# Moving the split-input staging, the FFN fills, the identity matrix and the Square scratch to other memory and other steps

A Trainium2 kernel in raw Bass, reviewed for correctness before it was run.

## The reference

~~~python
import numpy as np
import jax
import jax.numpy as jnp
def _softmax(x, axis=-1):
    return jax.nn.softmax(x, axis=axis)
def _gelu(x):
    return jax.nn.gelu(x, approximate=True)
def _silu(x):
    return jax.nn.silu(x)
def _sigmoid(x):
    return jax.nn.sigmoid(x)
def _layernorm(x, axis=-1, eps=1e-05):
    m = jnp.mean(x, axis=axis, keepdims=True)
    v = jnp.var(x, axis=axis, keepdims=True)
    return (x - m) / jnp.sqrt(v + eps)
def _scatter_add(tgt, idx, src, axis=0):
    return tgt.at[idx].add(src)
def _segment_sum(src, seg, n):
    return jax.ops.segment_sum(src, seg, n)
kernel_name = 'mk_recurrent_d1_jaxref_r4_8a5df0'
def setup_inputs(seed: int=0):
    np.random.seed(seed)
    _w = jnp.asarray
    def _L0_attn_setup():
        import jax, jax.numpy as jnp
        import numpy as np
        import math
        H = 16
        KV = 8
        D = 128
        HID = 512
        LAYER_IDX = 1
        LAMBDA_INIT = 0.8 - 0.6 * math.exp(-0.3 * LAYER_IDX)
        EPS = 1e-05
        key = jax.random.key(seed)
        ks = jax.random.split(key, 8)
        B, S = (2, 512)
        op_size = H * D + 2 * KV * D
        return {'hidden_states': jax.random.normal(ks[0], (B, S, HID), jnp.float32), 'Wqkv_w': jax.random.normal(ks[1], (op_size, HID), jnp.float32) * 0.02, 'Wqkv_b': jnp.zeros((op_size,), jnp.float32), 'lambda_q1': jax.random.normal(ks[2], (D,), jnp.float32) * 0.1, 'lambda_k1': jax.random.normal(ks[3], (D,), jnp.float32) * 0.1, 'lambda_q2': jax.random.normal(ks[4], (D,), jnp.float32) * 0.1, 'lambda_k2': jax.random.normal(ks[5], (D,), jnp.float32) * 0.1, 'subln_w': jnp.ones((2 * D,), jnp.float32), 'out_w': jax.random.normal(ks[6], (HID, H * D), jnp.float32) * 0.02, 'out_b': jnp.zeros((HID,), jnp.float32)}
    _L0_attn_in = _L0_attn_setup()
    def _L0_ffn_setup():
        import jax, jax.numpy as jnp
        import numpy as np
        BLOCK = 32
        FP4_MAX = 6.0
        FP4_EMAX = 2.0
        def _quant_dequant_mxfp4(x):
            shape = x.shape
            xb = x.reshape(*shape[:-1], shape[-1] // BLOCK, BLOCK)
            amax = jnp.max(jnp.abs(xb), axis=-1, keepdims=True)
            exp = jnp.floor(jnp.log2(jnp.maximum(amax, jnp.finfo(x.dtype).tiny))) - FP4_EMAX
            scale = jnp.where(amax > 0, jnp.exp2(exp), jnp.ones_like(amax))
            q = jnp.clip(xb / scale, -FP4_MAX, FP4_MAX)
            aq = jnp.abs(q)
            lsb = jnp.where(aq < 2.0, 0.5, jnp.where(aq < 4.0, 1.0, 2.0))
            qr = jnp.round(q / lsb) * lsb
            return (qr * scale).reshape(shape)
        key = jax.random.key(seed)
        k1, k2, k3 = jax.random.split(key, 3)
        B, S, K, N = (4, 512, 512, 512)
        inp = jax.random.normal(k1, (B, S, K), dtype=jnp.float32)
        weight = jax.random.normal(k2, (N, K), dtype=jnp.float32) * (1.0 / np.sqrt(K))
        bias = jax.random.normal(k3, (N,), dtype=jnp.float32) * 0.02
        return {'input': inp, 'weight': weight, 'bias': bias}
    _L0_ffn_in = _L0_ffn_setup()
    _d = {'L0_attn_hidden_states': _L0_attn_in['hidden_states'], 'L0_attn_Wqkv_w': _L0_attn_in['Wqkv_w'], 'L0_attn_Wqkv_b': _L0_attn_in['Wqkv_b'], 'L0_attn_lambda_q1': _L0_attn_in['lambda_q1'], 'L0_attn_lambda_k1': _L0_attn_in['lambda_k1'], 'L0_attn_lambda_q2': _L0_attn_in['lambda_q2'], 'L0_attn_lambda_k2': _L0_attn_in['lambda_k2'], 'L0_attn_subln_w': _L0_attn_in['subln_w'], 'L0_attn_out_w': _L0_attn_in['out_w'], 'L0_attn_out_b': _L0_attn_in['out_b'], 'L0_ffn_weight': _L0_ffn_in['weight'], 'L0_ffn_bias': _L0_ffn_in['bias']}
    _x0 = _d['L0_attn_hidden_states']
    _d['L0_attn_hidden_states'] = jax.random.normal(jax.random.fold_in(jax.random.key(seed), 1), (8, 512, 512), dtype=_x0.dtype)
    del _x0
    return _d
def reference(L0_attn_hidden_states, L0_attn_Wqkv_w, L0_attn_Wqkv_b, L0_attn_lambda_q1, L0_attn_lambda_k1, L0_attn_lambda_q2, L0_attn_lambda_k2, L0_attn_subln_w, L0_attn_out_w, L0_attn_out_b, L0_ffn_weight, L0_ffn_bias):
    def _L0_attn_ref(hidden_states, Wqkv_w, Wqkv_b, lambda_q1, lambda_k1, lambda_q2, lambda_k2, subln_w, out_w, out_b):
        import jax, jax.numpy as jnp
        import numpy as np
        import math
        H = 16
        KV = 8
        D = 128
        HID = 512
        LAYER_IDX = 1
        LAMBDA_INIT = 0.8 - 0.6 * math.exp(-0.3 * LAYER_IDX)
        EPS = 1e-05
        B, S, _ = hidden_states.shape
        qkv = hidden_states @ Wqkv_w.T + Wqkv_b
        q, k, v = jnp.split(qkv, [H * D, H * D + KV * D], axis=-1)
        q = q.reshape(B, S, H // 2, 2, D)
        k = k.reshape(B, S, KV // 2, 2, D)
        v = v.reshape(B, S, KV // 2, 2 * D)
        rep = H // KV
        k = jnp.repeat(k, rep, axis=2)
        v = jnp.repeat(v, rep, axis=2)
        scale = D ** (-0.5)
        causal = jnp.tril(jnp.ones((S, S), bool))
        neg = jnp.finfo(jnp.float32).min
        def attn_map(qi, ki):
            s = jnp.einsum('bqhd,bkhd->bhqk', qi, ki) * scale
            s = jnp.where(causal, s, neg)
            return jax.nn.softmax(s, axis=-1)
        p1 = attn_map(q[:, :, :, 0], k[:, :, :, 0])
        p2 = attn_map(q[:, :, :, 1], k[:, :, :, 1])
        lam1 = jnp.exp(jnp.sum(lambda_q1 * lambda_k1))
        lam2 = jnp.exp(jnp.sum(lambda_q2 * lambda_k2))
        lam = lam1 - lam2 + LAMBDA_INIT
        p = p1 - lam * p2
        o = jnp.einsum('bhqk,bkhe->bqhe', p, v)
        rms = jax.lax.rsqrt(jnp.mean(o * o, axis=-1, keepdims=True) + EPS)
        o = o * rms * subln_w
        o = o * (1.0 - LAMBDA_INIT)
        o = o.reshape(B, S, H * D)
        return o @ out_w.T + out_b
    def _L0_ffn_ref(input, weight, bias):
        import jax, jax.numpy as jnp
        import numpy as np
        BLOCK = 32
        FP4_MAX = 6.0
        FP4_EMAX = 2.0
        def _quant_dequant_mxfp4(x):
            shape = x.shape
            xb = x.reshape(*shape[:-1], shape[-1] // BLOCK, BLOCK)
            amax = jnp.max(jnp.abs(xb), axis=-1, keepdims=True)
            exp = jnp.floor(jnp.log2(jnp.maximum(amax, jnp.finfo(x.dtype).tiny))) - FP4_EMAX
            scale = jnp.where(amax > 0, jnp.exp2(exp), jnp.ones_like(amax))
            q = jnp.clip(xb / scale, -FP4_MAX, FP4_MAX)
            aq = jnp.abs(q)
            lsb = jnp.where(aq < 2.0, 0.5, jnp.where(aq < 4.0, 1.0, 2.0))
            qr = jnp.round(q / lsb) * lsb
            return (qr * scale).reshape(shape)
        orig_shape = input.shape
        a = _quant_dequant_mxfp4(input.reshape(-1, orig_shape[-1]))
        w = _quant_dequant_mxfp4(weight)
        out = jnp.einsum('mk,nk->mn', a, w) + bias
        return out.reshape(*orig_shape[:-1], weight.shape[0])
    x = L0_attn_hidden_states
    xn = _layernorm(x, axis=-1)
    s = _L0_attn_ref(xn, L0_attn_Wqkv_w, L0_attn_Wqkv_b, L0_attn_lambda_q1, L0_attn_lambda_k1, L0_attn_lambda_q2, L0_attn_lambda_k2, L0_attn_subln_w, L0_attn_out_w, L0_attn_out_b)
    g = _silu(_L0_ffn_ref(xn, L0_ffn_weight, L0_ffn_bias))
    x = x + s * g
    return x
_drawn_inputs = setup_inputs
def setup_inputs(seed=0):
    import zlib
    import numpy as np
    out = dict(_drawn_inputs(seed))
    spreads = {'L0_attn_Wqkv_b': (0.0, 0.1), 'L0_attn_subln_w': (1.0, 0.2), 'L0_attn_out_b': (0.0, 0.1)}
    factors = {'L0_attn_lambda_k1': 7.845, 'L0_attn_lambda_q2': 8.0, 'L0_ffn_bias': 8.0}
    for name, (base, spread) in spreads.items():
        noise = np.random.default_rng([zlib.crc32(name.encode()), seed]).standard_normal(out[name].shape)
        drawn = base * np.exp(spread * noise) if base else spread * noise
        out[name] = jnp.asarray(drawn.astype(out[name].dtype))
    for name, factor in factors.items():
        out[name] = (out[name] * factor).astype(out[name].dtype)
    return out
~~~

## The kernel before

This version passed the check below.

Parts that the change does not touch are left out, as marked.

~~~python
import math
from collections import namedtuple
from contextlib import ExitStack
import concourse.bass as bass
from concourse import mybir
F32 = mybir.dt.float32
F16 = mybir.dt.float16
BF16 = mybir.dt.bfloat16
I32 = mybir.dt.int32
ALU = mybir.AluOpType
ACT = mybir.ActivationFunctionType
AX = mybir.AxisListType
MAX_REDUCE = bass.bass_isa.ReduceOp.max
P = 128
B, S, HID = 8, 512, 512
NT = S // P
NC = HID // P
G = 4
CH = 4096
D = 128
E = 2 * D
QC, KC, VC = 0, 16, 24
OC = 16
STEPS = 8
NS = G * STEPS
LAYER = 1
LAMBDA_INIT = 0.8 - 0.6 * math.exp(-0.3 * LAYER)
EPS = 1e-5
HID_ROOT = math.sqrt(HID) * 1.001
EXP_MASK = 0x7F800000
X_SCALE = 16.0
ON_SCALE = 2.0 ** 11
SQ_SCALE = 2.0 ** -4 / ON_SCALE
MASKED = -2.0 ** 126
BIG = 2.0 ** 127
AHEAD = 2
PH = 4 - AHEAD
ROUND = (22 << 23) + (1 << 22)
QUANT = 6
QLINKS = 5
W_STEP = 5
X_STEP = 5
FFN_STEP = 10
QUANT_AT = {(s + ds, slot): [(k + a, op) for a, op in ops] for s, k in ((1, 0), (3, 2)) for ds, slot, ops in (
    (0, "maxima", [(0, 0), (0, 1), (0, 2), (0, 3)]),
    (0, "projected", [(0, 4), (0, 5), (1, 0), (1, 1), (1, 2), (1, 3)]),
    (1, "projected", [(1, 4), (1, 5)]))}
NORM_AT = {7: range(NT)}
PROJ_AT = tuple(range(STEPS))
PROJ = [("k", 0), ("k", 1), ("q", 0), ("q", 1), ("q", 2), ("q", 3), ("v", 0), ("v", 1)]
LAST_PIECES = [[(0, 1), (1, 2), (2, 3), (3, 4), (4, 6), (6, 9), (9, 12), (12, 16)], [(0, 16)]]
LAST_STEP = 3 * STEPS - 2
def schedule(has_prev, has_next):
    steps = [[] for _ in range(NS)]
    for g in (1, 2, 3):
        at = (None, PROJ_AT, PROJ_AT[:6] + (7, 8), (0, 1, 1, 2, 3, 3, 4, 5))[g]
        for s, (kind, j) in zip(at, PROJ):
            steps[(g - 1) * STEPS + s].append((kind, g, j))
    for k in range(NT):
        if has_prev:
            steps[2 * k + 1].append(("out", 0, k))
        steps[FFN_STEP + k].append(("ffn", 0, k))
    if has_next:
        last = 3 * STEPS
        for s, (kind, j) in zip(PROJ_AT, PROJ):
            steps[last + s].append((kind, 0, j))
    else:
        pieces = [(k, p) for k in range(NT - 2) for p in range(len(LAST_PIECES[k]))]
        for s, (k, p) in enumerate(pieces):
            steps[LAST_STEP + s].insert(0, ("last", p, k))
    return steps
PROLOGUE = [(kind, 0, j) for kind, j in PROJ]
X_SPLIT = {15: 0, 17: 1, 18: 2, 19: 3}
X_TURN = {21: (0, 1), 22: (2, 3)}
Fill = namedtuple("Fill", "kind g j n hi v ffn gate out bank prev")
def plan():
    n = hi = v = ffn = 0
    used, held, bank = [-1, -1], None, 1
    rows = []
    for b in range(-1, B):
        steps = schedule(b > 0, b < B - 1) if b >= 0 else [PROLOGUE]
        for step in steps:
            row = []
            for kind, g, j in step:
                gate = 4 * b + j
                out = 4 * b + (j if kind == "last" else j - NT)
                bank = held if kind == "last" and g else 1 - (bank if held is None else held)
                row.append(Fill(kind, g, j, n, hi, v, ffn, gate, out, bank, used[bank]))
                if kind == "last":
                    held = bank if LAST_PIECES[j][g][1] < OC else None
                used[bank] = n
                n += 1
                hi += kind in ("q", "k")
                v += kind == "v"
                ffn += kind == "ffn"
            rows.append(row)
    end = []
# ... lines 98 to 103 left out
FIRST, PLAN, END = plan()
assert len(FIRST) % 2 == 0
NSTEPS = B * NS
def place(n):
    return n // NS, n % NS // STEPS, n % STEPS, (n % STEPS // 2 + 1) * P
def fill_of(kind, b, g, j):
    rows = [FIRST, *PLAN]
    lo = max(0, b * NS + 1 - (NS // 4 if g == 0 and kind in ("q", "k", "v") else 0))
    for row in rows[lo:lo + NS + NS // 4]:
        for f in row:
# ... lines 114 to 116 left out
WB = 2 * NC * G
OB = OC * HID // 512
SETUP_BANKS = 4
def setup_order():
    order = [("w", n) for n in range(8)]
    i = 0
    for n in range(8, WB):
        order.append(("w", n))
        if n % 3 == 2 and n >= 14:
            order.append(("fill", i))
            i += 1
    return order + [("fill", m) for m in range(i, len(PROLOGUE))] + [("scores", 0)] + [("o", n) for n in range(OB)] \
        + [("ahead", 0)]
def build(nc, x_d, wqkv_d, bqkv_d, lq1_d, lk1_d, lq2_d, lk2_d, sub_d, ow_d, ob_d, fw_d, fb_d, out_d):
# ... lines 131 to 133 left out
    with ctx:
        def sb(name, shape, dt):
            return ctx.enter_context(nc.sbuf_tensor(name, shape, dt))
        def sem(name):
            return ctx.enter_context(nc.semaphore(name))
        wqkv = sb("wqkv", [P, 2, NC, CH], F16)
        wout = sb("wout", [P, 2, OC, HID], F16)
        wffn = sb("wffn", [P, NC, HID], BF16)
        xT = sb("xT", [P, 2, NC, S], F16)
        heads = sb("heads", [P, 8192], F32)
        qkv = sb("qkv", [P, 8192], F32)
        oT = heads[:].bitcast(F16).rearrange("p (c s t) -> p c s t", s=2, c=OC)
        qkv16 = qkv[:].bitcast(F16).rearrange("p (u n) -> p u n", u=2)
        qT = [qkv16[:, u, 0:4096].rearrange("p (s c t) -> p s c t", s=2, c=4) for u in range(2)]
        kT = [qkv16[:, u, 4096:6144].rearrange("p (s c t) -> p s c t", s=2, c=2) for u in range(2)]
        vv = [qkv16[:, u, 6144:8192].rearrange("p (s k e) -> p s k e", s=2, k=NT) for u in range(2)]
        xin = sb("xin", [P, NT, HID], F32)
        aq = sb("aq", [P, NT, HID], BF16)
        gate = sb("gate", [P, NT, HID], F32)
        pp = sb("pp", [P, S], F32)
        ph = sb("ph", [P, PH, 2 * S], F16)
        pT = sb("pT", [P, AHEAD, 2 * NT, P], F16)
        on = sb("on", [P, 2, 2, 2, P], F16)
        junk = sb("junk", [P, E], BF16)
        v32 = sb("v32", [P, 2, E], F32)
        res = sb("res", [P, HID], F32)
        xres = sb("xres", [P, HID], F32)
        ident = sb("ident", [P, P], F32)
        mask = sb("mask", [P, S], BF16)
        vbias = sb("vbias", [P, G, E], F32)
        obias = sb("obias", [P, HID], F32)
        fbias = sb("fbias", [P, HID], F32)
        bnat = v32[0:34, 0, 0:P]
        lam4, lam2 = pp, v32[:, 1, :]
        t2 = v32[:].rearrange("p a e -> p (a e)")
        aqT = [t[:].bitcast(BF16)[:, u * HID:(u + 1) * HID].rearrange("p (a t) -> p a t", a=NC)
               for t in (xres, res) for u in range(2)]
        xh = [t[:].bitcast(F16).rearrange("p (s h) -> p s h", s=2) for t in (res, xres)]
        xh += [aq[:, 2 * u:2 * u + 2, :].bitcast(F16) for u in range(2)]
        spare = pT[:, 1, :, :].rearrange("p c t -> p (c t)").bitcast(F32)
        bT = spare[:, 0:34]
        babs, bgrp, bound = [spare[:, 64 + 32 * t:96 + 32 * t].rearrange("p (g c) -> p g c", g=G) for t in range(3)]
        amax = sb("amax", [P, G, 8], F32)
        scl = sb("scl", [P, G, 8], F32)
        bsc = sb("bsc", [P, G, 8], F32)
        ssc = sb("ssc", [P, 16], F32)
        small = sb("small", [P, 64], F32)
        neglam, sigma, cout = small[:, 0:1], small[:, 1:2], small[:, 2:3]
        eg = small[:, 4:8]
        subs = small[:, 8:10]
        minushalf = small[:, 10:11]
        eps = small[:, 11:12]
        apart = small[:, 40:41]
        half = small[:, 41:42]
        root_hid = small[:, 42:43]
        one = small[:, 43:44]
        minusone = small[:, 44:45]
        oamax = small[:, 12:20]
        lamv = small[:, 24:32]
        otmp = small[:, 32:40]
        ebias = sb("ebias", [P, 2, 2], F32)
        psum_l = sb("psum_l", [P, 6, 2], F32)
        recip = sb("recip", [P, 1], F32)
        var = sb("var", [P, 1], F32)
        coef = sb("coef", [P, 2], F32)
        sumsq = sb("sumsq", [P, 2], F32)
        norm = sb("norm", [P, 6, 2], F32)
        stats = sb("stats", [P, NT, 6], F32)
        mv = sb("mv", [P, NT, 2], F32)
        rstd = sb("rstd", [P, NT, 3], F32)
        am = sb("am", [P, 3, 16], F32)
        ps = ctx.enter_context(nc.psum_tensor("ps", [P, 8, 512], F32))
        fbank = [ps[:, 0, :], ps[:, 1, :]]
        sc_ps = [ps[:, 2:4, :], ps[:, 4:6, :]]
        o_ps = [ps[:, 6, 0:E], ps[:, 7, 0:E]]
        ld_small = sem("ld_small")
        ld_lam = sem("ld_lam")
        ld_bias = sem("ld_bias")
        ld_w = [sem(f"ld_w{n}") for n in range(16)]
        ld_ow = [sem(f"ld_ow{n}") for n in range(8)]
        ld_fw = sem("ld_fw")
        ld_x = sem("ld_x")
        ld_res = sem("ld_res")
        res_free = sem("res_free")
        consts = sem("consts")
        su_link = sem("su_link")
        su_pool = sem("su_pool")
        su_sq = sem("su_sq")
        su_req = sem("su_req")
        su_red = sem("su_red")
        su_scale = sem("su_scale")
        su_exp = sem("su_exp")
        su_bT = sem("su_bT")
        su_pe = sem("su_pe")
        su_hi = sem("su_hi")
        su_free = sem("su_free")
        scores_done = sem("scores_done")
# ... lines 231 to 245 left out
        oT_done = [sem(f"oT_done{h}") for h in range(2)]
        fill_done = sem("fill_done")
        fill_hi = sem("fill_hi")
        fill_free = sem("fill_free")
# ... lines 250 to 273 left out
        def wait(eng, s, value):
            if isinstance(value, int) and value <= 0:
                return
            eng.wait_ge(s, value)
        def slot(kind, n):
            t = n if kind == "w" else n + 4
            base = qkv if t < 8 else heads
            return base[:, (t % 8) * 1024:(t % 8 + 1) * 1024].rearrange("p (a n) -> p a n", a=2)
        def setup_bank(m):
            return ps[:, 4 + m % SETUP_BANKS, :]
        def tile_chunk(n):
# ... lines 285 to 293 left out
        def _(sp):
# ... lines 295 to 309 left out
            def transpose_x(n):
                k = n % NT
                sp.wait_ge(xh_lo, n + 1)
                sp.dma_start_transpose(xT[:, :, :, k * P:(k + 1) * P].rearrange("p s a t -> p (s a) t"),
                                       xh[k].rearrange("p s h -> p (s h)")).then_inc(xT_done[k], 16)
            for k in range(NT):
                transpose_x(k)
            for n in range(4, 16):
                load_w(n)
            sp.dma_start(gate[:], fw_d.rearrange("(k p) h -> p k h", p=P)).then_inc(ld_fw, 16)
            for n in range(8):
                sp.wait_ge(su_sq, n // 4 + 2)
                sp.wait_ge(su_pe, 2 * (n + 5))
                nb, half = n // 2, n % 2
                sp.dma_start(slot("o", n), ow_d[nb * P:(nb + 1) * P, half * 1024:(half + 1) * 1024]
                             .rearrange("p (a n) -> p a n", a=2)).then_inc(ld_ow[n], 16)
            def transpose_p(n):
                w = place(n)[3]
                wait(sp, ph_lo, n + 1)
                wait(sp, pv_done, n - AHEAD + 1)
                sp.dma_start_transpose(pT[:, n % AHEAD, 0:2 * w // P, :], ph[:, n % PH, 0:2 * w])\
                  .then_inc(pT_done[n % AHEAD], 16)
            def transpose_o(n):
                b, g, r, _ = place(n)
                i, h = r // 2, r % 2
                wait(sp, on_lo, n + 1)
                if b and g == 0:
                    sp.wait_ge(fill_done, fill_of("out", b, 0, i) + 1)
                c = 4 * g + 2 * h
                sp.dma_start_transpose(oT[:, c:c + 2, :, i * P:(i + 1) * P].rearrange("p c s t -> p (c s) t"),
                                       on[:, h].rearrange("p c s t -> p (c s t)")).then_inc(oT_done[h], 16)
            def residual(b, k):
                sp.dma_start(xres[:], x_v[b, :, k, :]).then_inc(ld_res, 16)
            def store(b, k):
                sp.wait_ge(summed, b * NT + k + 1)
                sp.dma_start(out_v[b, :, k, :], res[:]).then_inc(res_free, 16)
            for n in range(AHEAD - 1):
                transpose_p(n)
            for n in range(NSTEPS):
                b, s = n // NS, n % NS
                if n + AHEAD - 1 < NSTEPS:
                    transpose_p(n + AHEAD - 1)
                if n == NSTEPS - 1:
                    store(b, 0)
                    residual(b, 1)
                if s == X_STEP and b + 1 < B:
                    sp.wait_ge(q_done, b * NT + 2 * NT if b else NT)
                    sp.dma_start(xin[:], x_v[b + 1]).then_inc(ld_x, 16)
                if b == 0 and W_STEP < s <= W_STEP + NT:
                    k = s - W_STEP - 1
                    sp.wait_ge(q_done, NT + k + 1)
                    sp.dma_start_transpose(wffn[:, :, k * P:(k + 1) * P], gate[:, k, :].bitcast(BF16)[:, 0:HID])\
                      .then_inc(wT_done, 16)
                for k in X_TURN.get(s, ()) if b + 1 < B else ():
                    sp.wait_ge(fill_done, fill_of("v", b, G - 1, k // 2) + 1)
                    transpose_x((b + 1) * NT + k)
                if s == 0 and b:
                    sp.wait_ge(xT_done[1], 16 * (b + 1))
                    residual(b - 1, 0)
                if b and s in (3, 5, 7, 9):
                    store(b - 1, (s - 3) // 2)
                    if s < 9:
                        residual(b - 1, (s - 1) // 2)
                if b == B - 1 and s == LAST_STEP:
                    residual(b, 0)
                for k in {FFN_STEP - 1: (0, 1), FFN_STEP: (2, 3)}.get(s, ()):
                    if k == 0:
                        sp.wait_ge(q_done, (b + 1) * NT + (NT if b else 0))
                    if k == 2:
                        sp.wait_ge(res_free, 16 + 16 * b * NT)
                    sp.dma_start_transpose(aqT[k], aq[:, k, :]).then_inc(aT_done[k], 16)
                if b and s < STEPS and s % 2:
                    continue
                if b and 0 < s <= STEPS:
                    transpose_o(n - 2)
                if n:
                    transpose_o(n - 1)
            transpose_o(NSTEPS - 1)
            for k in range(1, NT):
                if k > 1:
                    residual(B - 1, k)
                store(B - 1, k)
            sp.wait_ge(res_free, 16 + 16 * B * NT)
        @block.tensor
        def _(pe):
            mm, tr = nc.tensor.matmul, nc.tensor.transpose
            def split3(out, pairs, start=True, stop=True):
                n = len(pairs)
                for j, ((ah, al), (bh, bl)) in enumerate(pairs):
                    mm(out, ah, bh, start=start and j == 0, stop=False)
                    mm(out, ah, bl, start=False, stop=False)
                    last = mm(out, al, bh, start=False, stop=stop and j == n - 1)
                return last
            def fill(f):
                kind, g, j = f.kind, f.g, f.j
                wait(pe, fill_free, f.prev + 1)
# ... lines 406 to 422 left out
                else:
# ... lines 424 to 432 left out
                    if end == OC:
                        for h in range(2):
                            pe.wait_ge(oT_done[h], 16 * (heads_in + (G - 1) * NT))
                        last = split3(bank, pairs[OC - 4:], start=False)
                last.then_inc(fill_done, 1)
            def scores(n):
                b, g, r, w = place(n)
                i, h = r // 2, r % 2
                if r < 2 and n >= 2:
                    pe.wait_ge(fill_free, fill_of("q", b, g, 2 * h + 1) + 1)
                wait(pe, ph_lo, n - 1)
                for m in range(2):
# ... lines 445 to 452 left out
            def attend(n):
# ... lines 454 to 459 left out
                v = vv[g % 2]
                split3(o_ps[u], [((pT[:, t, k, :], pT[:, t, i + 1 + k, :]), (v[:, 0, k, :], v[:, 1, k, :]))
                                 for k in range(i + 1)]).then_inc(pv_done, 1)
            pe.wait_ge(consts, 10)
            pe.wait_ge(ld_small, 32)
            tr(ps[:, 7, 0:34], bnat, ident[0:34, 0:34]).then_inc(su_bT, 1)
            pe.wait_ge(su_link, 1)
            for kind, n in setup_order():
                if kind == "fill":
                    if n == 0:
                        for k in range(NT):
                            pe.wait_ge(xT_done[k], 16)
                        pe.wait_ge(su_free, 8)
                    fill(FIRST[n])
                    continue
                if kind == "scores":
                    pe.wait_ge(fill_free, len(PROLOGUE) - 4)
                    scores(0)
                    continue
                if kind == "ahead":
                    pe.wait_ge(su_free, WB + OB)
                    pe.wait_ge(fill_free, len(PROLOGUE) - 2)
                    for a in range(1, AHEAD):
                        scores(a)
                    continue
                m = n + (WB if kind == "o" else 0)
                pe.wait_ge((ld_w if kind == "w" else ld_ow)[n // 2], 16)
                wait(pe, su_free, m - (SETUP_BANKS - 1))
                for c in range(4):
                    last = tr(setup_bank(m)[:, c * P:(c + 1) * P], slot(kind, n // 2)[:, n % 2, c * P:(c + 1) * P], ident[:])
                last.then_inc(su_pe, 1)
            for n in range(NSTEPS):
                b, s = n // NS, n % NS
                if n + AHEAD < NSTEPS:
                    scores(n + AHEAD)
                for f in PLAN[n]:
                    if f.kind == "k" and f.g == 0 and f.j == 0:
                        for k in range(NT):
                            pe.wait_ge(xT_done[k], 16 * (b + 2))
                    elif f.kind == "ffn":
                        pe.wait_ge(wT_done, 16 * NT)
                        pe.wait_ge(aT_done[f.j], 16 * (b + 1))
                    fill(f)
                attend(n)
            for f in END:
                fill(f)
        @block.scalar
        def _(act):
            run = nc.scalar.activation
            act.wait_ge(su_req, 1)
            run(lamv[:, 2:4], lamv[:, 0:2], ACT.Exp).then_inc(su_exp, 1)
            def square(n):
                t, a = n // 2, n % 2
                act.wait_ge(ld_w[t], 16)
                c, col = tile_chunk(t) + a, 2 * (t % 4) + a
                ins = run(wqkv[:, 0, :, c * P:(c + 1) * P], slot("w", t)[:, a, :].rearrange("p (a n) -> p a n", a=NC),
                          ACT.Square, accum_out=amax[:, t // 4, col:col + 1])
                if n % 8 == 7:
                    ins.then_inc(su_sq, 1)
            def w_high(n):
# ... lines 520 to 522 left out
                c, col = tile_chunk(t) + a, 2 * (t % 4) + a
                run(wqkv[:, 0, :, c * P:(c + 1) * P], setup_bank(n).rearrange("p (a n) -> p a n", a=NC),
                    ACT.Copy, scale=scl[:, t // 4, col:col + 1]).then_inc(su_hi, 1)
            def o_square(t):
                act.wait_ge(ld_ow[t], 16)
                nb, c0 = t // 2, t % 2 * 8
                ins = run(wout[:, 0, c0:c0 + 8, nb * P:(nb + 1) * P],
                          slot("o", t).rearrange("p a (c n) -> p (a c) n", n=P), ACT.Square,
                          accum_out=oamax[:, t:t + 1])
                if t == 7:
                    ins.then_inc(su_sq, 1)
            def o_high(n):
                act.wait_ge(su_scale, G + 1)
                act.wait_ge(su_pe, WB + n + 1)
                nb, c0 = n // 4, n % 4 * 4
                v = setup_bank(WB + n).rearrange("p (c e n) -> p e c n", c=2, e=2)
                w = wout[:, 0, c0:c0 + 4, nb * P:(nb + 1) * P].rearrange("p (c e) n -> p e c n", e=2)
                for e in range(2):
                    last = run(w[:, e], v[:, e], ACT.Copy, scale=subs[:, e:e + 1])
                last.then_inc(su_hi, 1)
            def fill(f):
                kind, g, j, n = f.kind, f.g, f.j, f.n
                bank = fbank[f.bank]
                if kind in ("q", "k"):
                    act.wait_ge(fill_done, n + 1)
                    run(dst(kind, g, j, 0), bank, ACT.Identity, bias=bsc[:, g, scol(kind, g, j):scol(kind, g, j) + 1])\
                        .then_inc(fill_hi, 1)
                elif kind == "v":
                    act.wait_ge(fill_free, n + 1)
                    run(vv[g % 2][:, 0, 2 * j:2 * j + 2, :], v32[:], ACT.Copy).then_inc(v_hi, 1)
                elif kind == "ffn":
                    act.wait_ge(fill_free, n + 1)
                    wait(act, gate_done, f.gate)
                    wait(act, v_lo, f.v)
                    run(t2, gate[:, j, :], ACT.Tanh, scale=0.5).then_inc(tanh_done, 1)
            def exps(n):
                u, w = n % 2, place(n)[3]
                wait(act, eps_done, n - 5)
                for a, m in enumerate((1, 0)):
                    act.wait_ge(max_done, 2 * n + a + 1)
                    sc = sc_ps[u][:, m, 0:w]
                    if m == 0:
                        wait(act, comb_done, n)
                    run(sc if m else pp[:, 0:w], sc, ACT.Exp, bias=ebias[:, u, m:m + 1], scale=-1.0,
                        accum_out=psum_l[:, n % 6, m:m + 1]).then_inc(exp_done, 1)
            def p_hi(n):
                u, w = n % 2, place(n)[3]
                act.wait_ge(comb_done, n + 1)
                if n >= PH:
                    act.wait_ge(pT_done[(n - PH) % AHEAD], 16 * ((n - PH) // AHEAD + 1))
                run(ph[:, n % PH, 0:w], sc_ps[u][:, 1, 0:w], ACT.Copy, scale=sigma).then_inc(ph_hi, 1)
            def square_o(n):
                act.wait_ge(pv_done, n + 1)
                run(junk[:], o_ps[n % 2], ACT.Square, scale=SQ_SCALE, accum_out=sumsq[:, n % 2:n % 2 + 1])\
                    .then_inc(sq_done, 1)
            def normalised(n):
                h = n % 2
                act.wait_ge(norm_done, n + 1)
                wait(act, oT_done[h], 16 * (n // 2))
                run(on[:, h, :, 0, :], o_ps[h].rearrange("p (c t) -> p c t", c=2), ACT.Copy,
                    scale=norm[:, n % 6, 1:2]).then_inc(on_hi, 1)
            def x_hi(n):
                act.wait_ge(xn_done, n + 1)
                if n % NT == 0 and n:
                    act.wait_ge(res_free, 16 + 16 * (n - NT))
                    act.wait_ge(q_done, 2 * NT)
                run(xh[n % NT][:, 0, :], xin[:, n % NT, :], ACT.Copy, scale=X_SCALE).then_inc(xh_hi, 1)
            for n in range(4):
                square(n)
            for k in range(NT):
                x_hi(k)
            for n in range(4, 8):
                square(n)
            for kind, n in setup_order():
                if kind == "fill":
                    fill(FIRST[n])
                elif kind == "w":
                    if n >= WB - 8:
# ... lines 601 to 613 left out
            def layer_norm(k, n):
                act.wait_ge(centred, n + 1)
                run(xin[:, k, :], xin[:, k, :], ACT.Identity, scale=rstd[:, n % NT, 1:2], bias=rstd[:, n % NT, 2:3])\
                    .then_inc(xn_done, 1)
            for n in range(NSTEPS):
                b, s = n // NS, n % NS
                late = n and any(f.kind == "out" for f in PLAN[n - 1])
                if n and not late:
                    square_o(n - 1)
# ... lines 623 to 639 left out
        def _(dve):
            ts, tt, stt = nc.vector.tensor_scalar, nc.vector.tensor_tensor, nc.vector.scalar_tensor_tensor
            links = [0]
            def link(ins):
                links[0] += 1
                ins.then_inc(su_link, 1)
                dve.wait_ge(su_link, links[0])
            def power_scale(out, value, power, done=None):
                link(ts(value, value, 2.0 ** -30, None, ALU.max))
                link(ts(value.bitcast(I32), value.bitcast(I32), EXP_MASK, None, ALU.bitwise_and))
# ... lines 650 to 654 left out
            def quantise(op, src, q1, q2, out, n):
# ... lines 656 to 660 left out
                if op == 0:
                    wait(dve, round_done, n)
                    ts(q1.bitcast(I32), src.bitcast(I32), EXP_MASK, None, ALU.bitwise_and).then_inc(q_link, 1)
                elif op == 1:
                    nc.vector.tensor_reduce(out=am[:, 0, :], in_=blk(src), axis=AX.X, op=ALU.max,
                                            apply_absolute_value=True).then_inc(q_link, 1)
                elif op == 2:
                    wait(dve, q_link, base + 2)
                    ts(bits[:, 1, :], bits[:, 0, :], EXP_MASK, None, ALU.bitwise_and).then_inc(q_link, 1)
                    wait(dve, q_link, base + 3)
                    ts(bits[:, 2, :], bits[:, 1, :], float(ROUND - (2 << 23)), None, ALU.add).then_inc(q_link, 1)
                elif op == 3:
                    wait(dve, q_link, base + 4)
                    stt(out=blk(q1.bitcast(I32)), in0=blk(q1.bitcast(I32)), scalar=float(ROUND),
                        in1=wide(bits[:, 2, :]), op0=ALU.add, op1=ALU.max).then_inc(step_done, 1)
# ... lines 676 to 679 left out
                else:
                    wait(dve, q_link, base + 5)
                    stt(out=blk(out), in0=wide(am[:, 1, :]), scalar=-1.5, in1=blk(q2), op0=ALU.mult,
                        op1=ALU.max).then_inc(q_done, 1)
# ... lines 684 to 765 left out
            def quantise_w(k, op):
                if (k, op) == (0, 0):
                    dve.wait_ge(ld_fw, 16)
                quantise(op, gate[:, k, :], res[:], xres[:], gate[:, k, :].bitcast(BF16)[:, 0:HID], NT + k)
            def fill(f):
                kind, g, j, n = f.kind, f.g, f.j, f.n
                bank = fbank[f.bank]
# ... lines 773 to 777 left out
                elif kind == "v":
                    dve.wait_ge(fill_done, n + 1)
                    wait(dve, v_lo, f.v)
                    wait(dve, gate_done, f.ffn)
                    tt(v32[:], bank.rearrange("p (a e) -> p a e", a=2),
                       vbias[:, g, :].unsqueeze(1).broadcast_to([P, 2, E]), ALU.add).then_inc(fill_free, 1)
                elif kind == "ffn":
                    dve.wait_ge(fill_done, n + 1)
                    wait(dve, gated, f.gate - NT + 1)
                    tt(gate[:, j, :], bank, fbias[:], ALU.add).then_inc(fill_free, 1)
                elif kind == "last" and LAST_PIECES[j][g][1] < OC:
                    dve.wait_ge(fill_done, n + 1)
                    nc.vector.memset(apart, 0.0).then_inc(fill_free, 1)
                else:
                    dve.wait_ge(fill_done, n + 1)
                    dve.wait_ge(res_free, 16 * (f.out + 1))
                    stt(out=res[:], in0=bank, scalar=cout, in1=obias[:], op0=ALU.mult, op1=ALU.add)\
# ... lines 795 to 839 left out
            for kind, n in setup_order():
# ... lines 841 to 857 left out
                else:
                    if n == 0:
                        o_scales()
                    o_low(n)
            def prepare(b, s, slot):
                for k, op in QUANT_AT.get((s, slot), ()):
                    quantise_x(b, k, op)
                if b == 0 and W_STEP <= s < W_STEP + NT:
                    for op in range(4) if slot == "maxima" else range(4, QUANT):
                        quantise_w(s - W_STEP, op)
                for k in NORM_AT.get(s, ()) if slot == "projected" and b + 1 < B else ():
                    layer_norm(k, (b + 1) * NT + k, (b + 2) * 16)
            for n in range(NSTEPS):
                b, s = n // NS, n % NS
                late = [f for f in PLAN[n - 1] if f.kind == "out"] if n else []
                if n + AHEAD - 1 < NSTEPS:
                    combine(n + AHEAD - 1)
                if n + AHEAD < NSTEPS and not late:
                    maxima(n + AHEAD, 1)
                if n + AHEAD - 1 < NSTEPS:
                    p_lo(n + AHEAD - 1)
                for f in late:
                    fill(f)
                if n + AHEAD < NSTEPS:
                    if late:
                        maxima(n + AHEAD, 1)
                    maxima(n + AHEAD, 0)
                prepare(b, s, "maxima")
                if n:
                    normalised_lo(n - 1)
                for f in PLAN[n]:
                    if f.kind != "out":
                        fill(f)
                prepare(b, s, "projected")
                if s in X_SPLIT and b + 1 < B:
                    x_lo((b + 1) * NT + X_SPLIT[s])
            normalised_lo(NSTEPS - 1)
            for f in END:
                fill(f)
        @block.gpsimd
        def _(pool):
            pt = nc.gpsimd.tensor_tensor
            for m in (ident, mask):
                nc.gpsimd.memset(m[:], 0.0).then_inc(consts, 1)
            pool.wait_ge(consts, 2)
            for m in (ident,):
                nc.gpsimd.affine_select(out=m[:], in_=m[:], compare_op=ALU.not_equal, fill=1.0, base=0,
                                        pattern=[[-1, P]], channel_multiplier=1).then_inc(consts, 1)
            nc.gpsimd.affine_select(out=mask[:, S - P:S], in_=mask[:, S - P:S], compare_op=ALU.is_ge, fill=MASKED,
                                    base=0, pattern=[[-1, P]], channel_multiplier=1).then_inc(consts, 1)
            for v, value in ((eps, EPS), (minushalf, -0.5), (half, 0.5), (root_hid, HID_ROOT), (one, 1.0), (minusone, -1.0)):
                nc.gpsimd.memset(v, value).then_inc(consts, 1)
            nc.gpsimd.memset(res[:], 0.0).then_inc(res_free, 16)
            pool.wait_ge(consts, 10)
            def round_off(src, q1, q2, n):
                wait(pool, step_done, n + 1)
                pt(q2, src, q1, ALU.add).then_inc(q_added, 1)
                wait(pool, q_added, n + 1)
                pt(q2, q2, q1, ALU.subtract).then_inc(round_done, 1)
            def root(n):
                m, r = mv[:, n % NT, :], rstd[:, n % NT, :]
                wait(pool, stat2, n + 1)
                pt(r[:, 0:1], m[:, 1:2], eps, ALU.add).then_inc(veps, 1)
                wait(pool, veps, n + 1)
                pt(r[:, 1:2], r[:, 0:1], minushalf, ALU.pow).then_inc(rstd_done, 1)
                wait(pool, rstd_done, n + 1)
                nc.gpsimd.tensor_scalar(r[:, 2:3], m[:, 0:1], r[:, 1:2], minusone, ALU.mult, ALU.mult).then_inc(centred, 1)
            links = [0]
            def link(ins):
# ... lines 927 to 929 left out
            def bounds(g):
# ... lines 931 to 935 left out
                link(pt(b, b, babs[:, g, :], ALU.add))
                nc.gpsimd.partition_all_reduce(amax[:, g, :], b, P, MAX_REDUCE).then_inc(su_red, 1)
            for k in range(NT):
                root(k)
# ... lines 940 to 942 left out
            def round_x(b, k):
                round_off(xin[:, k, :], t2 if b else res[:], xin[:, k, :], b * NT + k + (NT if b else 0))
            def v_low(g, j, nv):
                pool.wait_ge(v_hi, nv + 1)
# ... lines 947 to 950 left out
            link(pt(otmp[:, 0:1], otmp[:, 0:1], half, ALU.pow))
            nc.gpsimd.partition_all_reduce(otmp[:, 2:4], otmp[:, 0:2], P, MAX_REDUCE).then_inc(su_red, 1)
            v_low(0, 1, 1)
            def gating(f):
                pool.wait_ge(tanh_done, f.gate + 1)
                pt(t2, t2, one.broadcast_to([P, HID]), ALU.add).then_inc(tanh_one, 1)
                pool.wait_ge(tanh_one, f.gate + 1)
                pt(gate[:, f.j, :], t2, gate[:, f.j, :], ALU.mult).then_inc(gate_done, 1)
            def finish(f):
                pool.wait_ge(fill_free, f.n + 1)
                pt(res[:], res[:], gate[:, f.j, :], ALU.mult).then_inc(gated, 1)
                pool.wait_ge(gated, f.out + 1)
                pool.wait_ge(ld_res, (f.out + 1) * 16)
                pt(res[:], res[:], xres[:], ALU.add).then_inc(summed, 1)
            def eps_of(n):
                g = place(n)[1]
                l1, nr = psum_l[:, n % 6, 0:1], norm[:, n % 6, :]
                pool.wait_ge(exp_done, 2 * n + 2)
                wait(pool, on_lo, n - 5)
                nc.gpsimd.tensor_scalar(nr[:, 0:1], l1, l1, eg[:, g:g + 1], ALU.mult, ALU.mult).then_inc(eps_done, 1)
            def norm_of(n):
                nr = norm[:, n % 6, :]
                pool.wait_ge(sq_done, n + 1)
                pool.wait_ge(eps_done, n + 1)
                pt(var[:], nr[:, 0:1], sumsq[:, n % 2:n % 2 + 1], ALU.add).then_inc(var_done, 1)
                pool.wait_ge(var_done, n + 1)
                pt(nr[:, 1:2], var[:], minushalf, ALU.pow).then_inc(norm_done, 1)
# ... lines 978 to 1005 left out
_INS = ["L0_attn_hidden_states", "L0_attn_Wqkv_w", "L0_attn_Wqkv_b", "L0_attn_lambda_q1", "L0_attn_lambda_k1",
        "L0_attn_lambda_q2", "L0_attn_lambda_k2", "L0_attn_subln_w", "L0_attn_out_w", "L0_attn_out_b",
        "L0_ffn_weight", "L0_ffn_bias"]
def kernel(**inputs):
# ... lines 1010 to 1015 left out
    for name in _INS:
        a = _np.ascontiguousarray(inputs[name])
        arrays[f"in_{name}"] = a
        args.append(nc.dram_tensor(f"in_{name}", a.shape, _mybir.dt.from_np(a.dtype), kind="ExternalInput").ap())
    args.append(nc.dram_tensor("out_x", (B, S, HID), F32, kind="ExternalOutput").ap())
# ... lines 1021 to 1024 left out
~~~

## The change

The change frees SBUF and spreads work more evenly over the 32 steps of a batch. The fp16 high/low halves of the normalised input move from `res`, `xres` and `aq` into the four slices of `gate`. The FFN fills move from steps 10–13 to steps 22–25, when `gate` is needed again, and the group 2 projections take regular steps. `ident` shares the setup-only spare half of `pT`, and the discarded Square output goes to the unused half of each `o_ps` bank.

~~~diff
--- before.py
+++ after.py
@@ -33,15 +33,15 @@
 SQ_SCALE = 2.0 ** -4 / ON_SCALE
 MASKED = -2.0 ** 126
 BIG = 2.0 ** 127
 AHEAD = 2
-PH = 4 - AHEAD
+PH = 2
 ROUND = (22 << 23) + (1 << 22)
 QUANT = 6
 QLINKS = 5
 W_STEP = 5
 X_STEP = 5
-FFN_STEP = 10
+FFN_STEP = 22
 QUANT_AT = {(s + ds, slot): [(k + a, op) for a, op in ops] for s, k in ((1, 0), (3, 2)) for ds, slot, ops in (
     (0, "maxima", [(0, 0), (0, 1), (0, 2), (0, 3)]),
     (0, "projected", [(0, 4), (0, 5), (1, 0), (1, 1), (1, 2), (1, 3)]),
     (1, "projected", [(1, 4), (1, 5)]))}
@@ -52,9 +52,9 @@
 LAST_STEP = 3 * STEPS - 2
 def schedule(has_prev, has_next):
     steps = [[] for _ in range(NS)]
     for g in (1, 2, 3):
-        at = (None, PROJ_AT, PROJ_AT[:6] + (7, 8), (0, 1, 1, 2, 3, 3, 4, 5))[g]
+        at = (None, PROJ_AT, PROJ_AT, (0, 1, 1, 2, 3, 3, 4, 5))[g]
         for s, (kind, j) in zip(at, PROJ):
             steps[(g - 1) * STEPS + s].append((kind, g, j))
     for k in range(NT):
         if has_prev:
@@ -69,9 +69,9 @@
         for s, (k, p) in enumerate(pieces):
             steps[LAST_STEP + s].insert(0, ("last", p, k))
     return steps
 PROLOGUE = [(kind, 0, j) for kind, j in PROJ]
-X_SPLIT = {15: 0, 17: 1, 18: 2, 19: 3}
+X_SPLIT = {14: 0, 16: 1, 18: 2, 19: 3}
 X_TURN = {21: (0, 1), 22: (2, 3)}
 Fill = namedtuple("Fill", "kind g j n hi v ffn gate out bank prev")
 def plan():
     n = hi = v = ffn = 0
@@ -153,13 +153,11 @@
         pp = sb("pp", [P, S], F32)
         ph = sb("ph", [P, PH, 2 * S], F16)
         pT = sb("pT", [P, AHEAD, 2 * NT, P], F16)
         on = sb("on", [P, 2, 2, 2, P], F16)
-        junk = sb("junk", [P, E], BF16)
         v32 = sb("v32", [P, 2, E], F32)
         res = sb("res", [P, HID], F32)
         xres = sb("xres", [P, HID], F32)
-        ident = sb("ident", [P, P], F32)
         mask = sb("mask", [P, S], BF16)
         vbias = sb("vbias", [P, G, E], F32)
         obias = sb("obias", [P, HID], F32)
         fbias = sb("fbias", [P, HID], F32)
@@ -167,12 +165,12 @@
         lam4, lam2 = pp, v32[:, 1, :]
         t2 = v32[:].rearrange("p a e -> p (a e)")
         aqT = [t[:].bitcast(BF16)[:, u * HID:(u + 1) * HID].rearrange("p (a t) -> p a t", a=NC)
                for t in (xres, res) for u in range(2)]
-        xh = [t[:].bitcast(F16).rearrange("p (s h) -> p s h", s=2) for t in (res, xres)]
-        xh += [aq[:, 2 * u:2 * u + 2, :].bitcast(F16) for u in range(2)]
+        xh = [gate[:, k, :].bitcast(F16).rearrange("p (s h) -> p s h", s=2) for k in range(NT)]
         spare = pT[:, 1, :, :].rearrange("p c t -> p (c t)").bitcast(F32)
         bT = spare[:, 0:34]
+        ident = spare[:, 256:384]
         babs, bgrp, bound = [spare[:, 64 + 32 * t:96 + 32 * t].rearrange("p (g c) -> p g c", g=G) for t in range(3)]
         amax = sb("amax", [P, G, 8], F32)
         scl = sb("scl", [P, G, 8], F32)
         bsc = sb("bsc", [P, G, 8], F32)
@@ -205,8 +203,9 @@
         ps = ctx.enter_context(nc.psum_tensor("ps", [P, 8, 512], F32))
         fbank = [ps[:, 0, :], ps[:, 1, :]]
         sc_ps = [ps[:, 2:4, :], ps[:, 4:6, :]]
         o_ps = [ps[:, 6, 0:E], ps[:, 7, 0:E]]
+        junk = [ps[:, 6, E:2 * E], ps[:, 7, E:2 * E]]
         ld_small = sem("ld_small")
         ld_lam = sem("ld_lam")
         ld_bias = sem("ld_bias")
         ld_w = [sem(f"ld_w{n}") for n in range(16)]
@@ -363,17 +362,17 @@
                 for k in X_TURN.get(s, ()) if b + 1 < B else ():
                     sp.wait_ge(fill_done, fill_of("v", b, G - 1, k // 2) + 1)
                     transpose_x((b + 1) * NT + k)
                 if s == 0 and b:
-                    sp.wait_ge(xT_done[1], 16 * (b + 1))
                     residual(b - 1, 0)
                 if b and s in (3, 5, 7, 9):
                     store(b - 1, (s - 3) // 2)
                     if s < 9:
                         residual(b - 1, (s - 1) // 2)
-                if b == B - 1 and s == LAST_STEP:
+                if b == B - 1 and s == FFN_STEP + 3:
+                    sp.wait_ge(fill_done, fill_of("ffn", b, 0, 1) + 1)
                     residual(b, 0)
-                for k in {FFN_STEP - 1: (0, 1), FFN_STEP: (2, 3)}.get(s, ()):
+                for k in {10: (0, 1), 11: (2, 3)}.get(s, ()):
                     if k == 0:
                         sp.wait_ge(q_done, (b + 1) * NT + (NT if b else 0))
                     if k == 2:
                         sp.wait_ge(res_free, 16 + 16 * b * NT)
@@ -485,9 +484,9 @@
                 m = n + (WB if kind == "o" else 0)
                 pe.wait_ge((ld_w if kind == "w" else ld_ow)[n // 2], 16)
                 wait(pe, su_free, m - (SETUP_BANKS - 1))
                 for c in range(4):
-                    last = tr(setup_bank(m)[:, c * P:(c + 1) * P], slot(kind, n // 2)[:, n % 2, c * P:(c + 1) * P], ident[:])
+                    last = tr(setup_bank(m)[:, c * P:(c + 1) * P], slot(kind, n // 2)[:, n % 2, c * P:(c + 1) * P], ident)
                 last.then_inc(su_pe, 1)
             for n in range(NSTEPS):
                 b, s = n // NS, n % NS
                 if n + AHEAD < NSTEPS:
@@ -572,9 +571,9 @@
                     act.wait_ge(pT_done[(n - PH) % AHEAD], 16 * ((n - PH) // AHEAD + 1))
                 run(ph[:, n % PH, 0:w], sc_ps[u][:, 1, 0:w], ACT.Copy, scale=sigma).then_inc(ph_hi, 1)
             def square_o(n):
                 act.wait_ge(pv_done, n + 1)
-                run(junk[:], o_ps[n % 2], ACT.Square, scale=SQ_SCALE, accum_out=sumsq[:, n % 2:n % 2 + 1])\
+                run(junk[n % 2], o_ps[n % 2], ACT.Square, scale=SQ_SCALE, accum_out=sumsq[:, n % 2:n % 2 + 1])\
                     .then_inc(sq_done, 1)
             def normalised(n):
                 h = n % 2
                 act.wait_ge(norm_done, n + 1)
@@ -896,13 +895,13 @@
                 fill(f)
         @block.gpsimd
         def _(pool):
             pt = nc.gpsimd.tensor_tensor
-            for m in (ident, mask):
-                nc.gpsimd.memset(m[:], 0.0).then_inc(consts, 1)
+            for m in (ident, mask[:]):
+                nc.gpsimd.memset(m, 0.0).then_inc(consts, 1)
             pool.wait_ge(consts, 2)
             for m in (ident,):
-                nc.gpsimd.affine_select(out=m[:], in_=m[:], compare_op=ALU.not_equal, fill=1.0, base=0,
+                nc.gpsimd.affine_select(out=m, in_=m, compare_op=ALU.not_equal, fill=1.0, base=0,
                                         pattern=[[-1, P]], channel_multiplier=1).then_inc(consts, 1)
             nc.gpsimd.affine_select(out=mask[:, S - P:S], in_=mask[:, S - P:S], compare_op=ALU.is_ge, fill=MASKED,
                                     base=0, pattern=[[-1, P]], channel_multiplier=1).then_inc(consts, 1)
             for v, value in ((eps, EPS), (minushalf, -0.5), (half, 0.5), (root_hid, HID_ROOT), (one, 1.0), (minusone, -1.0)):
~~~

## The check

The check is the build for the chip, then a run in the instruction-level simulator with its race detector on. The run must end, and the outputs must be finite and agree with the reference within bounds. The ways it can end:

A. it passes
B. a data race: two accesses to the same memory (SBUF, PSUM or DRAM) that nothing orders, a PSUM bank conflict among them
C. a semaphore race: a wait that different increments can meet, or an increment or clear that is not ordered with a wait and can change what the wait sees
D. deadlock or hang: instructions wait on each other for ever, whether the build finds the cycle, the simulator stops, or the run times out
E. NaN or inf turns up in an output or on the way
F. wrong values: finite, but they differ from the reference by more than the check allows
G. a read of memory that was never written or still holds another tile's data, or an access out of bounds
H. the build refuses the kernel: no space, an operand or instruction that the hardware rules do not allow, or a check of the builder such as low-precision accumulation
I. the chip stops the program with an error

## The review, before the run

**`gate` as `xh`: the largest change.** `xh[k]` now aliases `gate[:, k, :]`. So `gate` has new writers (ACT `x_hi`, DVE `x_lo`) and a new asynchronous reader, the DMA in `transpose_x`, which signals only `xT_done[k]`. Every later overwrite of `gate[:, k, :]` must follow that semaphore. There are three handovers.

1. Prologue. SP issues `transpose_x(0..3)`, then `load_w(4..15)`, then `sp.dma_start(gate[:], fw_d...)`. Sixteen `w` loads have sixteen distinct slots in `qkv` and `heads`, so `load_w` needs no wait, and none on `xT_done` is visible. PE waits for `xT_done[k]`, but that does not hold SP. The Trainium skill's page "DMA: Bandwidth & Descriptors" says that DMAs on one queue are not a substitute for a completion wait. The old code agreed: it guarded such a reuse with `sp.wait_ge(xT_done[1], 16 * (b + 1))` before `residual`.

2. Batch 0, step 14. The `wffn` transposes at SP steps 6–9 read `gate[:, k, :].bitcast(BF16)[:, 0:HID]`, bytes 0–1023 of each row slice. `x_hi(4)` writes `xh[0][:, 0, :]`, the same bytes. It waits for `xn_done`, `res_free >= 16` and `q_done >= 8`. `q_done` says DVE wrote the quantised weights, not that the DMA has read them. The only visible wait on `wT_done` is PE's in front of an FFN fill. That was at step 10; now it is at step 22, after all four splits (14, 16, 18, 19).

3. Every batch with a successor. `X_TURN` issues the transposes of `xh[0]` and `xh[1]` at SP step 21. At step 22 DVE runs FFN fill 0, `tt(gate[:, j, :], bank, fbias[:], ALU.add)`, after `fill_done` and `gated >= 4(b-1)+1`. PE's fill waits for `wT_done` and `aT_done[0]`, neither of which covers `xT_done[0]`. PE's `xT_done` wait stands before `("k", 0, 0)` at step 24, and FFN 2 precedes it in that row. FIFO completion on the queue would not close fill 0 either. `transpose_o(20)` follows the x transposes in SP step 21, and its first consumer is `normalised(22)`, around step 23.

**`aqT` held from step 10 to step 25.** `residual(b-1, 0)` lost its guard, but `xres` no longer holds `xh`. SP has passed `transpose_p`'s `pv_done` wait, which covers PE through `attend` of the previous batch's last step, so the FFN reads are over. In the last batch `residual(b, 0)` waits for FFN fill 1. `res` is first rewritten by a finishing `last` piece at step 29, after FFN 2 and 3. Safe.

**Fill banks in the last batch.** At steps 22–25 a `last` piece and an FFN share a row. `held` puts the FFN in the other bank and `prev` follows each bank. `fill_free` still counts in plan order. Safe.

**`ident` in `spare[:, 256:384]`.** It is clear of `bT` (0–33) and the bounds (64–159). `transpose_p` first reaches column 256 at n = 5, with six chunks. That needs scores PE issues after all setup transposes. Safe.

**`junk` in PSUM.** It is fp32 in the upper half of the bank that ACT is reading. `attend` precedes through `pv_done`, and the later readers follow through `sq_done` and `norm_done`. No new bank conflict found.

**`v32`/`t2`.** The v fills fall at steps 6–7, 14–15, 20–21 and 30–31, the tanh work at 22–25. `f.v`, `f.ffn` and `gate_done` keep them apart.

**Counts and numerics.** `PH` keeps its value 2, and `fill_of` still finds FFN rows in its window. No arithmetic changes. `x_hi` one step earlier relies on a layer norm placement that is not shown; a hang there is unlikely.

The least trusted place is the set of unguarded overwrites of `gate` behind DMA transposes. The first in program order is the `fw_d` load. All three lack a completion wait in the code shown.

Chances: A 6%, B 86%, C 1%, D 2%, E 1%, F 2%, G 1%, H 1%, I 0%.

Forecast: B.

## The result

The version failed with a data race.

~~~text
RaceCondition: Single-core race (core 0)
WRITE(gate) without proper synchronization with prior op READ(gate) that updates xT_done0 to 16, but this WRITE only waited on xT_done0 >= 0. Both are SDMA packets (numbered per (queue, engine) ring, over the whole run, in the order their producers registered them): prior is packets on HWDGE queue of SP (qSPDynamicHW) engines 0,1,2,3,4,5,6,7,8,9,10,11,12,13,14,15 (#14 on engine 0); current is packets on HWDGE queue of SP (qSPDynamicHW) engines 0,1,2,3,4,5,6,7,8,9,10,11,12,13,14,15 (#30 on engine 0): the two DMAs spray these bytes over their engines differently (or the simulator does not know w [cut]
Prior Instruction I-67 :  SP DmaTransposeAnt wait:S[xh_lo]>=1 out=[dt.float16@xT_set:[[4096, 128], [512, 8], [1, 128]]] in=[dt.float16@gate_set:[[4096, 128], [1, 1024]]] tile_src_rows=16 tile_src_cols=128  update:S[xT_done0]+=16
Current Instruction I-86 :  SP DMACopy out=[dt.float32@gate_set:[[2048, 128], [512, 4], [1, 512]]] in=[dt.float32@in_L0_ffn_weight_set:[[512, 128], [65536, 4], [1, 512]]] queue=qSPDynamicHW mode=Copy oob_is_err=True cce_op=AluOpType.bypass single_packet=False ant_dge_precooked=True  update:S[ld_fw]+=16
~~~

## The repair

A later version passed the same check. Against the failing version:

~~~diff
--- before.py
+++ after.py
@@ -309,18 +309,20 @@
             def transpose_x(n):
                 k = n % NT
                 sp.wait_ge(xh_lo, n + 1)
                 sp.dma_start_transpose(xT[:, :, :, k * P:(k + 1) * P].rearrange("p s a t -> p (s a) t"),
                                        xh[k].rearrange("p s h -> p (s h)")).then_inc(xT_done[k], 16)
             for k in range(NT):
                 transpose_x(k)
             for n in range(4, 16):
                 load_w(n)
+            for k in range(NT):
+                sp.wait_ge(xT_done[k], 16)
             sp.dma_start(gate[:], fw_d.rearrange("(k p) h -> p k h", p=P)).then_inc(ld_fw, 16)
             for n in range(8):
                 sp.wait_ge(su_sq, n // 4 + 2)
                 sp.wait_ge(su_pe, 2 * (n + 5))
                 nb, half = n // 2, n % 2
                 sp.dma_start(slot("o", n), ow_d[nb * P:(nb + 1) * P, half * 1024:(half + 1) * 1024]
                              .rearrange("p (a n) -> p a n", a=2)).then_inc(ld_ow[n], 16)
             def transpose_p(n):
                 w = place(n)[3]
@@ -578,19 +580,19 @@
                 h = n % 2
                 act.wait_ge(norm_done, n + 1)
                 wait(act, oT_done[h], 16 * (n // 2))
                 run(on[:, h, :, 0, :], o_ps[h].rearrange("p (c t) -> p c t", c=2), ACT.Copy,
                     scale=norm[:, n % 6, 1:2]).then_inc(on_hi, 1)
             def x_hi(n):
                 act.wait_ge(xn_done, n + 1)
                 if n % NT == 0 and n:
                     act.wait_ge(res_free, 16 + 16 * (n - NT))
-                    act.wait_ge(q_done, 2 * NT)
+                    act.wait_ge(wT_done, 16 * NT)
                 run(xh[n % NT][:, 0, :], xin[:, n % NT, :], ACT.Copy, scale=X_SCALE).then_inc(xh_hi, 1)
             for n in range(4):
                 square(n)
             for k in range(NT):
                 x_hi(k)
             for n in range(4, 8):
                 square(n)
             for kind, n in setup_order():
                 if kind == "fill":
@@ -777,18 +779,20 @@
                 elif kind == "v":
                     dve.wait_ge(fill_done, n + 1)
                     wait(dve, v_lo, f.v)
                     wait(dve, gate_done, f.ffn)
                     tt(v32[:], bank.rearrange("p (a e) -> p a e", a=2),
                        vbias[:, g, :].unsqueeze(1).broadcast_to([P, 2, E]), ALU.add).then_inc(fill_free, 1)
                 elif kind == "ffn":
                     dve.wait_ge(fill_done, n + 1)
                     wait(dve, gated, f.gate - NT + 1)
+                    if f.gate // NT + 1 < B:
+                        dve.wait_ge(xT_done[j], 16 * (f.gate // NT + 2))
                     tt(gate[:, j, :], bank, fbias[:], ALU.add).then_inc(fill_free, 1)
                 elif kind == "last" and LAST_PIECES[j][g][1] < OC:
                     dve.wait_ge(fill_done, n + 1)
                     nc.vector.memset(apart, 0.0).then_inc(fill_free, 1)
                 else:
                     dve.wait_ge(fill_done, n + 1)
                     dve.wait_ge(res_free, 16 * (f.out + 1))
                     stt(out=res[:], in0=bank, scalar=cout, in1=obias[:], op0=ALU.mult, op1=ALU.add)\
                         .then_inc(fill_free, 1)
~~~

## Which parts matter

Each of these was run through the same check:

- only the part of the repair at lines 318 to 318 (from `sp.dma_start(gate[:], fw_d.rearrange("(k p) h -> p k h", p=P)).then_in`) of the failing version: failed with a data race, as before
- only the part of the repair at lines 587 to 587 (from `act.wait_ge(q_done, 2 * NT)`) of the failing version: failed with a data race, as before
- only the part of the repair at lines 786 to 786 (from `tt(gate[:, j, :], bank, fbias[:], ALU.add).then_inc(fill_free, 1)`) of the failing version: failed with a data race, as before
- the repair without its part at lines 318 to 318 (from `sp.dma_start(gate[:], fw_d.rearrange("(k p) h -> p k h", p=P)).then_in`) of the failing version: failed with a data race, as before
- the repair without its part at lines 587 to 587 (from `act.wait_ge(q_done, 2 * NT)`) of the failing version: passed the check
- the repair without its part at lines 786 to 786 (from `tt(gate[:, j, :], bank, fbias[:], ALU.add).then_inc(fill_free, 1)`) of the failing version: failed with a data race, as before

## Why

The change makes `xh[k]` a view of `gate[:, k, :]`. Before it, `xh` lay in `res`, `xres` and `aq`, so the FFN weight load into `gate` shared no bytes with the x transposes. Now it does, and the SP code still has no wait on `xT_done` between the two.

Order of events on SP:

- `transpose_x(0)` waits for `xh_lo >= 1` and issues a DMA that reads `xh[0]`, now in `gate`. Its only completion signal is `xT_done[0]`. This is I-67, with `wait:S[xh_lo]>=1` and `update:S[xT_done0]+=16`.
- Three more x transposes and `load_w(4..15)` follow.
- `sp.dma_start(gate[:], fw_d...)` then overwrites all of `gate`. This is I-86.

PE waits for `xT_done[k]` before the prologue fills, but that does not hold SP. The load is therefore known to follow only `xT_done0 >= 0`. Both DMAs are on SP's HWDGE queue, but the message says they spray these bytes over their engines differently (or that the simulator does not know something; the text is cut there), so the simulator takes no order from the ring.

A second overwrite lacks order too. `X_TURN` issues the x transposes at SP steps 21 and 22. The move of `FFN_STEP` to 22 lets DVE run `tt(gate[:, j, :], bank, fbias[:], ALU.add)` for j = 0 at step 22. Its waits are `fill_done` and `gated`. PE's FFN fill waits for `wT_done` and `aT_done[j]`, and PE's `xT_done` waits stand before `("k", 0, 0)` at step 24, after FFN 2 in that row. So no explicit `xT_done` wait covers FFN 0, 1 and 2. FFN 3 at step 25 is already covered through PE.

The part runs decide what the repair needs:

- The SP loop `sp.wait_ge(xT_done[k], 16)` before the load is required: without it the check fails. It is a cure. Each `xT_done[k]` has had one transpose by then, so 16 means that DMA has completed.
- `dve.wait_ge(xT_done[j], 16 * (f.gate // NT + 2))` is required: without it the check fails. `f.gate` is 4b + j, so the value is 16(b + 2): the prologue transpose plus b + 1 later ones. The guard drops the last batch, which has no successor. This too is a cure.
- Changing `q_done` to `wT_done` in `x_hi` is not needed to pass this check. The repair without it passed, and with it alone the check still failed.

The first two points agree with each of those two parts failing alone.

Why the `x_hi` handover passes with `q_done` is not shown. One possibility, an inference, is that later transposes on the same queue cover the earlier reads. By step order `transpose_p(13)` is issued at SP step 12, after the `wffn` transposes at steps 6–9, and `p_hi(15)` on ACT waits for its `pT_done`. Where ACT calls `x_hi` and `p_hi` is left out. The `wT_done` wait states the dependency directly.

The part runs print only "data race", so the access pair in each is inferred. The other moves (`ident`, `junk`, the dropped wait before `residual`, the projection steps) are all in the version that passed and have nothing to do with the fault.

## On a chip

It could do harm on a chip: if a transpose were still reading `gate` when the load or the FFN add wrote it, `xT` would take FFN data in place of the split input, and the result would be wrong, and perhaps not finite, since fp32 bits read as fp16 halves can be inf or NaN. This rests on the Trainium skill's page "DMA: Bandwidth & Descriptors", which says that nothing orders DMAs across the 16 engines and that completion semaphores are the order an author has. Three x transposes and twelve weight loads lie between the reported pair, and how often it would strike is not shown.

## The review in hindsight

The review was right. The deciding step was to treat the aliasing as a new asynchronous reader of `gate` and then look for an `xT_done` wait on SP itself: "PE waits for `xT_done[k]`, but that does not hold SP." It also named the reported pair as the first in program order, and the FFN overwrite that the part runs show must be repaired.

One flaw is the second handover. "All three lack a completion wait in the code shown" gives it the same weight, but the repair without that part passed. For the FFN fill the review asked whether a later DMA on the same queue might cover the earlier one; for `x_hi` it did not ask. `p_hi`'s `act.wait_ge(pT_done[(n - PH) % AHEAD], ...)` was printed and was a candidate for such cover. This did not affect the letter.

## What to carry to other kernels

When a staging buffer read by a DMA is moved onto another tensor, list every writer of that tensor, DMA loads included. Each writer should wait for the reader's completion semaphore on its own engine or through a chain of waits, which states the dependency directly; a wait on a different engine that the writer does not itself follow is not enough, nor, where the message says that the two DMAs spray the bytes over their engines differently (or that the simulator does not know something), as here, is a place later in the same queue. When a step number moves as well, recheck which waits now come before the write. Repair each overwrite separately: here two were needed, and either alone still raced.
